# A change to a kernel

A Trainium2 kernel in raw Bass. Each change is traced through the code before it is run; then its result is given, and at the end why.

## The inputs

From the reference program:

~~~python
kernel_name = 'mk_metaformer_d1_conv_nhwc256_391ef7'
~~~

The reference program's inputs, by name, type and shape:

~~~text
x: float32 [4, 64, 64, 256]
L0_ffn_W_gat: float32 [256, 16]
L0_ffn_att_src: float32 [4, 4]
L0_ffn_att_dst: float32 [4, 4]
L0_ffn_b_gat: float32 [16]
L0_ffn_ln_gamma: float32 [16]
L0_ffn_ln_beta: float32 [16]
L0_ffn_W1: float32 [4, 256, 512]
L0_ffn_b1: float32 [4, 512]
L0_ffn_W2: float32 [4, 512, 256]
L0_ffn_b2: float32 [4, 256]
L0_ffn_edge_index: int32 [2, 1048576]
~~~

## The kernel

This version passes the check below. Parts that the changes do not touch are left out, as marked.

~~~python
import numpy as np
import concourse.bass as bass
from concourse import mybir
F32 = mybir.dt.float32
BF16 = mybir.dt.bfloat16
I32 = mybir.dt.int32
ALU = mybir.AluOpType
ACT = mybir.ActivationFunctionType
AX = mybir.AxisListType
P = 128
IMAGES, SIDE, D = 4, 64, 256
M = SIDE * SIDE
TOKENS = IMAGES * M
TILES = TOKENS // P
PAIRS = TILES // 2
PAIRS_OF_IMAGE = M // P // 2
DC = D // P
BANK = 512
CORR_CHUNKS = M // BANK
EXPERTS, HEADS, HID = 4, 4, 512
HC = HID // P
GAT = HEADS * EXPERTS
TAB = HEADS + GAT + HEADS
LN_C_EPS, LN_T_EPS, LN_G_EPS = 1e-6, 1e-5, 1e-5
EDGES = 1048576
ECOLS = EDGES // P
ECHUNK = 512
EQ = 4
CHUNK = EQ * P
MAX_CHUNKS = EDGES // CHUNK + TILES
CHUNK_COLS = (MAX_CHUNKS + 8 + P - 1) // P
# ... lines 32 to 35 left out
MASKED = -1.0e30
SUPER = P
GROUPS = SUPER // 4
# ... lines 39 to 46 stand in the diff
C_BEFORE = C_WINDOW + 2 * P - 1
C_PICK = C_BEFORE + 3 * GROUPS
C_LIFT = C_PICK + GROUPS
C_ALL = C_LIFT + 1
C_NET = C_ALL
WIRES = P
# ... lines 53 to 67 left out
    for at in range(0, WIRES, 2 * p):
# ... lines 69 to 74 left out
TICKS = len(GROUP_STAGES) + 1
# ... lines 76 to 95 left out
def shape_constants():
    c = np.zeros((P, C_TOTAL), np.float32)
    r = np.arange(P)
# ... lines 99 to 105 stand in the diff
    c[:, C_BEFORE:C_BEFORE + 3 * GROUPS] = r[:, None] < 4 * (np.arange(3 * GROUPS) % GROUPS)[None, :]
    g = r[:3 * GROUPS]
# ... lines 108 to 145 left out
class Tally:
    def __init__(self, engine, sem, base=0):
        self.engine, self.sem, self.base, self.n = engine, sem, base, 0
    def mark(self, instruction):
        self.n += 1
        return instruction.then_inc(self.sem, 1)
    def wait(self):
        self.engine.wait_ge(self.sem, self.base + self.n)
    def then(self, instruction):
        self.mark(instruction)
        self.wait()
class Buffers:
    pass
def build(nc, x, w_gat, att_src, att_dst, b_gat, ln_gamma, ln_beta, w1, b1, w2, b2, edges, consts, out):
    sb = nc.alloc_sbuf_tensor
    sem = nc.alloc_semaphore
    def scratch(name, shape, dt=F32):
        return nc.dram_tensor(name, shape, dt, kind="Internal").ap()
    settled = [sem(f"settled_{e}") for e in ("vector", "gpsimd", "sync", "tensor")]
    xnt_d = scratch("xnt_d", [P, DC, TOKENS])
    hk_d = scratch("hk_d", [P, DC, TOKENS])
    x2_d = scratch("x2_d", [TILES, P, D])
    y_d = scratch("y_d", [TILES, P, EXPERTS * D])
    table_d = scratch("table_d", [TOKENS, TAB])
# ... lines 170 to 172 left out
    chunk_tile_d = scratch("chunk_tile_d", [CHUNK_COLS, P], I32)
    loops_d = scratch("loops_d", [1, 2], I32)
# ... lines 175 to 184 stand in the diff
    cst = sb("cst", [P, C_ALL], F32)
    net = sb("net", [P, TICKS, WIRES], F32)
# ... lines 187 to 193 stand in the diff
    psum = nc.alloc_psum_tensor("psum", [P, 8, BANK], F32)
    ident = cst[:, C_IDENT:C_IDENT + P]
    ones = cst[:, C_ONES:C_ONES + P]
    iota = cst[:, C_IOTA:C_IOTA + P]
    def carve(first, shape, dt=F32):
        n = int(np.prod(shape))
        width = n if dt in (F32, I32) else n // 2
        v = arena[:, first:first + width]
        if dt is not F32:
            v = v.bitcast(dt)
        if len(shape) == 2:
            return v.rearrange("p (a b) -> p a b", a=shape[0])
        if len(shape) == 3:
            return v.rearrange("p (a b c) -> p a b c", a=shape[0], b=shape[1])
        return v
    b = Buffers()
    b.arena, b.att_dst, b.att_src, b.b1, b.b1s, b.b2 = (
        arena, att_dst, att_src, b1, b1s, b2)
    b.b2s, b.b_gat, b.carve, b.chunk_tile_d, b.consts, b.counts = (
        b2s, b_gat, carve, chunk_tile_d, consts, counts)
    b.cst, b.edges, b.eps, b.gat, b.gathered_d, b.ident = (
        cst, edges, eps, gat, gathered_d, ident)
    b.iota, b.iota_bf, b.ln_beta, b.ln_gamma, b.loops_d, b.ones = (
        iota, iota_bf, ln_beta, ln_gamma, loops_d, ones)
    b.ones_bf, b.order_bf, b.out_t, b.place_d, b.psum, b.rank_bf = (
        ones_bf, order_bf, out_t, place_d, psum, rank_bf)
    b.sb, b.sem, b.settled, b.sorted_d, b.table_d, b.w1 = (
        sb, sem, settled, sorted_d, table_d, w1)
    b.w1s, b.w2, b.w2s, b.w_gat, b.words_d, b.wtab = (
# ... lines 223 to 229 stand in the diff
    segment_max(nc, b)
# ... lines 231 to 233 left out
def prepare(nc, b):
    sem, carve, psum = b.sem, b.carve, b.psum
    const_in, weight_in = sem("const_in"), sem("weight_in")
    consts_cast = sem("consts_cast")
# ... lines 238 to 243 left out
    xt_out = [sem(f"xt_out{s}") for s in range(2)]
# ... lines 245 to 252 stand in the diff
    hi4 = carve(at + 3072, [ECHUNK], I32)
# ... lines 254 to 259 stand in the diff
    xn = [carve(at + 8704 + 1024 * s, [4, D]) for s in range(2)]
    xt = [b.xnt[:, :, s * 512:s * 512 + 512] for s in range(2)]
# ... lines 262 to 277 left out
    with nc.Block() as block:
        @block.sync
        def _(sp):
            sp.dma_start(b.cst[:], b.consts[:, 0:C_ALL]).then_inc(const_in, 16)
            sp.dma_start(b.net[:].rearrange("p t w -> p (t w)"), b.consts[:, C_NET:]).then_inc(const_in, 16)
            for n, v in enumerate((b.att_src.rearrange("h e -> (h e)"), b.att_dst.rearrange("h e -> (h e)"), b.b_gat,
                                   b.ln_gamma, b.ln_beta)):
                sp.dma_start(b.gat[:, n, :], v.rearrange("(o k) -> o k", o=1).broadcast_to([P, GAT])).then_inc(
# ... lines 286 to 288 left out
            with sp.Fori(0, N_E) as i:
                for s in range(2):
                    sp.wait_ge(edges_read, (i * 2 + s) if s == 0 else i * 2)
                    col = (i * 2 + s) * ECHUNK
# ... lines 293 to 300 stand in the diff
            for s in range(2):
                sp.dma_start(xs[s], x_q[s]).then_inc(x_in[s], 16)
            with sp.Fori(0, N_X) as i:
                for s in range(2):
                    sp.wait_ge(turned_copied, i * 2 + s + 1)
                    tok = (i * 2 + s) * 512
                    sp.dma_start(b.xnt_d[:, :, bass.ds(tok, 512)], xt[s]).then_inc(xt_out[s], 16)
                    sp.dma_start(b.hk_d[:, :, bass.ds(tok, 512)], ht[s]).then_inc(xt_out[s], 16)
# ... lines 309 to 315 stand in the diff
                sp.wait_ge(x_in[s], 16 * (N_X + 1))
        @block.vector
        def _(dve):
            t = Tally(dve, dve_step)
            nc.vector.memset(b.eps[:, 0:1], LN_C_EPS)
            nc.vector.memset(b.eps[:, 1:2], LN_T_EPS)
# ... lines 322 to 340 stand in the diff
                    t = Tally(dve, dve_step, base=k * STEPS + base)
# ... lines 342 to 354 stand in the diff
                        cols = slice(u * 64, u * 64 + 64)
                        nc.vector.tensor_tensor(hot16[h], hi4[:, cols].unsqueeze(2).broadcast_to([P, 64, 16]),
                                                b.iota[:, 0:16].unsqueeze(1).broadcast_to([P, 64, 16]), ALU.is_equal)
                        nc.vector.tensor_tensor(hot8[h], lo3[:, cols].unsqueeze(2).broadcast_to([P, 64, 8]),
                                                     b.iota[:, 0:8].unsqueeze(1).broadcast_to([P, 64, 8]),
                                                     ALU.is_equal).then_inc(hot_ready, 1)
                    dve.wait_ge(hot_used, (k + 1) * SUBS)
                    dve.wait_ge(edges_read, k)
                    nc.vector.tensor_tensor(b.counts[:], b.counts[:], psum[:, 0, 0:64], ALU.add).then_inc(
# ... lines 364 to 366 left out
            with dve.Fori(0, N_X) as i:
                for s in range(2):
# ... lines 369 to 374 left out
                    dve.sem_inc(b.settled[0], 1)
# ... lines 376 to 378 left out
                    nc.vector.tensor_scalar(var, mv[:, s, :, 1], LN_C_EPS, None, ALU.add).then_inc(stats_ready, 1)
# ... lines 380 to 414 left out
        def _(act):
# ... lines 416 to 419 left out
            with act.Fori(0, N_E) as i:
                for s in range(2):
                    k = i * 2 + s
                    act.wait_ge(words_made, k + 1)
                    act.dma_start(b.words_d[:, bass.ds(k * ECHUNK, ECHUNK)], words[:, s, :]).then_inc(word_out[s], 16)
            with act.Fori(0, N_X) as i:
                for s in range(2):
# ... lines 427 to 431 left out
                    for c in range(DC):
                        nc.scalar.activation(xt[s][:, c, :], psum[:, xt_bank[s][c], :], ACT.Copy)
                        last = nc.scalar.activation(ht[s][:, c, :], psum[:, ht_bank[s][c], :], ACT.Copy)
# ... lines 435 to 447 stand in the diff
    digits = carve(at + 3392, [2, P], BF16)
# ... lines 449 to 457 left out
    loops_i = carve(at + 3018, [2], I32)
# ... lines 459 to 470 stand in the diff
    place_made, small_made = sem("place_made"), sem("small_made")
    hot_ready, count_ready, count_copied, base_sum_ready, carry_sum_ready, carry_ready = (
        sem("rank_hot_ready"), sem("count_ready"), sem("count_copied"), sem("base_sum_ready"),
# ... lines 474 to 483 stand in the diff
                                    b.cst[:, C_FOLD:C_FOLD + 16].unsqueeze(2).broadcast_to([P, 16, 8]),
                                    ALU.mult).then_inc(fold_ready, 1)
# ... lines 486 to 491 left out
            nc.vector.tensor_scalar(carry[:, 0, :], starts, float(CHUNK), None, ALU.mult).then_inc(base_ready, 1)
# ... lines 493 to 498 left out
            t.then(nc.vector.tensor_tensor(before, ends.unsqueeze(1).broadcast_to([P, CHUNK_COLS, P]),
                                           b.cst[:, C_CID:C_CID + CHUNK_COLS].unsqueeze(2).broadcast_to(
                                               [P, CHUNK_COLS, P]), ALU.is_le))
            t.then(nc.vector.tensor_reduce(tile_f, before, AX.X, ALU.add))
# ... lines 503 to 512 stand in the diff
                    k = i * 2 + s
                    dve.wait_ge(base_sum_ready, k + 1)
                    t = Tally(dve, digit_step, base=k * 5)
                    t.then(nc.vector.tensor_copy(base_i[0:3 * GROUPS, :], psum[0:3 * GROUPS, 6, 0:P]))
                    for d in range(3):
                        r = slice(d * GROUPS, (d + 1) * GROUPS)
                        t.then(nc.vector.tensor_scalar(digit_i[r, :], base_i[r, :], 8 * d, 255,
# ... lines 520 to 530 stand in the diff
                t.then(nc.vector.tensor_scalar(over, v, BIG, 2.0 * BIG, ALU.is_lt, ALU.mult))
                if n >= 2:
                    dve.wait_ge(place_out[n % 2], 16)
# ... lines 534 to 539 stand in the diff
            nc.tensor.matmul(psum[:, 0, 0:P], b.ones, spread.rearrange("p a c -> p (a c)"), start=True,
                             stop=True).then_inc(totals_ready, 1)
            pe.wait_ge(base_ready, 1)
            def count(slot, g, bank):
                for j in range(4 * g, 4 * g + 4):
# ... lines 545 to 550 stand in the diff
                nc.tensor.matmul(psum[0:3 * GROUPS, 6, 0:P], lies_before, count_bf, start=True, stop=False)
                nc.tensor.matmul(psum[0:3 * GROUPS, 6, 0:P], b.ones[0:1, 0:3 * GROUPS], carry[0:1, s, :], start=False,
# ... lines 553 to 556 left out
            def ranks(k, s, first):
                bases(k, s)
                pe.wait_ge(digit_step, (k + 1) * 5)
                for g in range(GROUPS):
                    hs = hot[s][:, 4 * g:4 * g + 4, :]
                    out = psum[:, g % 4, :]
                    if not first or g >= 4:
                        pe.wait_ge(rank_used, k * GROUPS + (g - 3) if g >= 3 else k * GROUPS - (3 - g))
# ... lines 565 to 567 left out
                    for q in range(3):
                        nc.tensor.matmul(out[:, (q + 1) * P:], b.ones_bf[:],
# ... lines 570 to 596 stand in the diff
            with nc.allow_non_contiguous_dma("a few words"):
                sp.dma_start(b.chunk_tile_d.rearrange("q p -> p q"), tile_i).then_inc(small_out, 16)
            sp.dma_start(b.loops_d[:, :], loops_i[0:1, :]).then_inc(small_out, 16)
            for n in range(4):
                sp.wait_ge(place_made, n + 1)
                sp.dma_start(b.place_d[:, n * quarter:(n + 1) * quarter], place_i[:, n % 2, :]).then_inc(
# ... lines 603 to 606 left out
def pool_rows(nc, b):
    sem, carve, psum, sb = b.sem, b.carve, b.psum, b.sb
# ... lines 609 to 624 left out
    var = sb("var", [P, 2], F32)
    rs = sb("rs", [P, 2], F32)
# ... lines 627 to 633 stand in the diff
    carried = [sem(f"carried{g}") for g in range(2)]
    picked, resid_in, x2_ready, x2_out = sem("picked"), sem("resid_in"), sem("x2_ready"), sem("x2_out")
# ... lines 636 to 650 left out
    STEPS = 8
# ... lines 652 to 657 left out
        at = [min(PER_PAIR * n // FRONT_STEPS, PER_PAIR) for n in (step, step + 1)]
        return [divmod(n, TICKS) for n in range(*at)]
    with nc.Block() as block:
        @block.sync
        def _(sp):
            def load_rows(i):
                sp.dma_start(rows[:], b.xnt_d[:, :, bass.ds(i * (2 * P), 2 * P)]).then_inc(rows_in, 16)
# ... lines 665 to 677 left out
                sp.wait_ge(tn_ready, i + 1)
                sp.dma_start(x2[:], of(x_p, nxt)).then_inc(resid_in, 16)
# ... lines 680 to 685 stand in the diff
            for image in range(1, IMAGES + 1):
                first = PAIRS_OF_IMAGE * (image - 1) - 3 + (image > 1)
# ... lines 688 to 691 left out
                if image < IMAGES:
# ... lines 693 to 695 left out
                    sp.dma_start(b.xnt[:], b.hk_d[:, :, image * M:(image + 1) * M]).then_inc(hk_in, 16)
# ... lines 697 to 704 left out
        def _(pe):
            def front(i, j, t):
                if j == 0 and t == 0:
                    pe.wait_ge(hk_in, (i // PAIRS_OF_IMAGE + 1) * 16)
                    pe.wait_ge(rows_in, (i + 1) * 16)
                for s in range(SLOTS):
                    before = j * TICKS + t
# ... lines 712 to 716 left out
                    flat = z[s][:].rearrange("p n q -> p (n q)")
# ... lines 718 to 748 left out
            def table(i):
# ... lines 750 to 766 left out
            def down(i, e):
                pe.wait_ge(gelu_ready, (i * EXPERTS + (e + 1)) * HC)
# ... lines 769 to 792 left out
            for j in range(ROUNDS):
# ... lines 794 to 799 stand in the diff
            period(PAIRS - 1, False, True)
# ... lines 801 to 806 left out
        def _(dve):
            def residual(i):
# ... lines 809 to 816 left out
                dve.sem_inc(b.settled[0], 1)
# ... lines 818 to 859 left out
        def _(act):
            def front(i, j, t):
                for s in range(SLOTS):
                    act.wait_ge(fe_ready[s], i * PER_PAIR + (j * TICKS + t + 1))
                    bank = psum[:, 2 * s:2 * s + 2, :]
                    flat = z[s][:].rearrange("p n q -> p (n q)").rearrange("p (n q) -> p n q", n=2)
                    if t == 0:
                        last = nc.scalar.activation(flat, bank, ACT.Abs, bias=b.cst[:, C_LIFT:C_LIFT + 1],
                                                    scale=1.0 / D)
                    elif t < TICKS - 1:
                        last = nc.scalar.activation(flat, bank, ACT.Abs)
                    else:
# ... lines 872 to 875 left out
                        last = nc.scalar.activation(fresh_v[:, :, at:at + UNIT_GROUPS * WIRES], bank, ACT.Copy,
                                                    bias=-1.0)
# ... lines 878 to 896 left out
            def table(i):
# ... lines 898 to 962 left out
        def _(pool):
            per_sem = SCAT // SCAT_SEMS
            with pool.Fori(0, ECOLS // SCAT // 2) as i:
                for s in range(2):
# ... lines 967 to 973 left out
                    pool.sem_inc(b.settled[1], 1)
# ... lines 975 to 979 left out
            for k in range(SCAT_SEMS):
                pool.wait_ge(scattered[k], ECOLS // SCAT_SEMS * 16)
# ... lines 982 to 987 left out
def segment_max(nc, b):
    sem, carve, psum = b.sem, b.carve, b.psum
    table = carve(0, [TILES, TAB])
    top = carve(TILES * TAB, [TILES, HEADS])
    at = TILES * (TAB + HEADS)
# ... lines 993 to 997 left out
    low = [carve(at + 16 * s + 8, [EQ], I32) for s in range(2)]
    best = [carve(at + 16 * s + 12, [HEADS]) for s in range(2)]
# ... lines 1000 to 1005 stand in the diff
    source_ready, spread_ready, turned, best_ready, dve_step = (
        sem("source_ready"), sem("spread_ready"), sem("max_turned"), sem("best_ready"), sem("dve_step_max"))
# ... lines 1008 to 1011 left out
    with nc.Block() as block:
        @block.sync
        def _(sp):
            sp.dma_start(tiles_i[0:1, :], b.chunk_tile_d.rearrange("q p -> (q p)").rearrange("(o k) -> o k", o=1)
# ... lines 1016 to 1024 stand in the diff
                    sp.wait_ge(source_ready, i * 2 + (s + 1))
                    sp.dma_start(word[s], chunk(sorted_c, i * 2 + (s + 2))).then_inc(word_in[s], 16)
# ... lines 1027 to 1031 left out
            for s in range(2):
                sp.wait_ge(word_in[s], (pairs + 1) * 16)
                sp.sem_inc(b.settled[2], 1)
                sp.wait_ge(store_out[s], pairs * 16)
                sp.sem_inc(b.settled[2], 1)
        @block.vector
        def _(dve):
            def take_apart(i, s):
                dve.wait_ge(word_in[s], (i + 1) * 16)
                nc.vector.tensor_scalar(source[s], word[s], 8, None, ALU.logical_shift_right)
                nc.vector.tensor_scalar(low[s], word[s], 255, None, ALU.bitwise_and).then_inc(source_ready, 1)
                dve.wait_ge(source_ready, i * 2 + (s + 1))
                nc.vector.tensor_tensor(other[s], b.iota.unsqueeze(1).broadcast_to([P, EQ, P]),
                                        low[s].unsqueeze(2).broadcast_to([P, EQ, P]),
# ... lines 1046 to 1054 stand in the diff
                for s in range(2):
                    for q in range(EQ):
# ... lines 1057 to 1059 left out
                    nc.vector.tensor_tensor(
                        spread[s], other[s].unsqueeze(1).broadcast_to([P, HEADS, EQ, P]),
                        got[s][:, :, 0:HEADS].rearrange("p q h -> p h q").unsqueeze(3).broadcast_to(
                            [P, HEADS, EQ, P]), ALU.add).then_inc(spread_ready, 1)
                    dve.wait_ge(spread_ready, i * 2 + (s + 1))
                    take_apart(i + 1, s)
                for s in range(2):
# ... lines 1067 to 1070 left out
                    dve.wait_ge(best_ready, i * 4 + (2 * s + 2))
                    t = top[:, bass.ds(tile, 1), :].rearrange("p o h -> p (o h)")
# ... lines 1073 to 1079 stand in the diff
                    pe.wait_ge(spread_ready, i * 2 + (s + 1))
                    pe.wait_ge(best_ready, i * 4 + (2 * s - 2 if s else 0))
                    for h in range(HEADS):
                        for q in range(EQ):
                            last = nc.tensor.transpose(psum[:, 4 * s + h, q * P:(q + 1) * P], spread[s][:, h, q, :],
                                                       b.ident)
# ... lines 1086 to 1092 stand in the diff
                    pool.wait_ge(source_ready, i * 2 + (s + 1))
                    pool.wait_ge(spread_ready, (i * 2 + s) if s == 0 else i * 2)
                    pool.wait_ge(store_out[s], i * 16)
                    pool.sem_inc(b.settled[1], 1)
                    for q in range(EQ):
                        pool.indirect_dma_start(
                            out=got[s][:, q, :], out_offset=None, in_=b.table_d[:, :],
                            in_offset=bass.IndirectOffsetOnAxis(ap=source[s][:, q:q + 1], axis=0),
                            bounds_check=TOKENS - 1, oob_is_err=False).then_inc(got_in[s][q], 16)
def segment_sum(nc, b):
    sem, carve, psum = b.sem, b.carve, b.psum
    W = HEADS + GAT
    table = carve(0, [TILES, TAB])
    top = carve(TILES * TAB, [TILES, HEADS])
    at = TILES * (TAB + HEADS)
    sums = carve(at, [TILES, W])
    info = carve(at + TILES * W, [TILES, 2 * HEADS])
# ... lines 1110 to 1113 left out
    raw = carve(at, [TILES, HEADS])
    at += TILES * HEADS
    R = range(SUM_SLOTS)
# ... lines 1117 to 1123 left out
    at += 80 * SUM_SLOTS
    hot = [carve(at + 512 * s, [EQ, P]) for s in R]
# ... lines 1126 to 1137 stand in the diff
    def chunk(view, c):
        return view[bass.ds(c, 1)].rearrange("o p q -> (o p) q")
    def leaky(dve, t, v):
        t.then(nc.vector.scalar_tensor_tensor(v, v, 0.2, v, ALU.mult, ALU.max))
    with nc.Block() as block:
        @block.sync
        def _(sp):
            sp.dma_start(tiles_i[0:1, :], b.chunk_tile_d.rearrange("q p -> (q p)").rearrange("(o k) -> o k", o=1)
                         ).then_inc(setup_in, 16)
            sp.dma_start(loops_i[0:1, :], b.loops_d[:, :]).then_inc(setup_in, 16)
            sp.wait_ge(setup_in, 32)
# ... lines 1149 to 1155 left out
            for s in R:
                sp.wait_ge(chunk_in[s], rounds * 32)
                sp.sem_inc(b.settled[2], 1)
        @block.vector
        def _(dve):
            t = Tally(dve, info_step)
            t.then(nc.vector.tensor_copy(info[:, :, 0:HEADS], table[:, :, HEADS + GAT:]))
# ... lines 1163 to 1169 stand in the diff
                first = i * N
                for s in R:
                    dve.wait_ge(chunk_in[s], (i + 1) * 32)
                    nc.vector.tensor_scalar(low[s], word[s], 255, None, ALU.bitwise_and).then_inc(low_ready, 1)
                for s in R:
                    dve.wait_ge(low_ready, first + (s + 1))
                    dve.wait_ge(summed, first)
                    nc.vector.tensor_tensor(hot[s], b.iota.unsqueeze(1).broadcast_to([P, EQ, P]),
                                            low[s].unsqueeze(2).broadcast_to([P, EQ, P]),
                                            ALU.is_equal).then_inc(hot_ready, 1)
                for s in R:
                    dve.wait_ge(looked_up, first + (s + 1))
# ... lines 1182 to 1186 left out
                for s in R:
                    dve.wait_ge(exp_ready, first + (s + 1))
                    nc.vector.tensor_tensor(
# ... lines 1190 to 1192 left out
                        ALU.mult).then_inc(value_ready, 1)
# ... lines 1194 to 1200 left out
        def _(pe):
# ... lines 1202 to 1204 left out
            with pe.Fori(0, rounds) as i:
                first = i * N
                for s in R:
                    pe.wait_ge(hot_ready, first + (s + 1))
                    pe.wait_ge(copied, first)
# ... lines 1210 to 1212 left out
                for s in R:
                    pe.wait_ge(copied, first + (s + 1))
                    pe.wait_ge(z_step, first * 3)
                    pe.wait_ge(added, first + 1)
# ... lines 1217 to 1222 left out
                for s in R:
                    pe.wait_ge(value_ready, first + (s + 1))
# ... lines 1225 to 1228 left out
        @block.scalar
# ... lines 1230 to 1235 stand in the diff
                    act.wait_ge(turned, first + (s + 1))
                    act.wait_ge(looked_up, first)
                    nc.scalar.activation(hot_t[s].rearrange("p q e -> p (q e)"), psum[:, s, :], ACT.Copy).then_inc(
                        copied, 1)
                for s in R:
                    act.wait_ge(z_step, (first + (s + 1)) * 3)
                    act.wait_ge(summed, first)
                    nc.scalar.activation(value[s][:, :, 0:HEADS], z[s], ACT.Exp).then_inc(exp_ready, 1)
def route(nc, b):
    sem, carve, psum = b.sem, b.carve, b.psum
    W = HEADS + GAT
    table = carve(0, [TILES, TAB])
    at = TILES * (TAB + HEADS)
    sums = carve(at, [TILES, W])
    info = carve(at + TILES * W, [TILES, 2 * HEADS])
# ... lines 1251 to 1330 left out
    sem, carve = b.sem, b.carve
# ... lines 1332 to 1409 left out
~~~

## The check

Each version is built for the chip and then run in the instruction-level simulator with its race detector on. The run must end, and the outputs must be finite and agree with the reference within bounds. A version can fail by a data race, a semaphore race, a deadlock, NaN or inf, wrong values, a read of memory that it has not written, or a refusal by the build. The simulator fills memory that was never written with NaN and refuses most reads of bytes that still belong to an earlier tile.

## Change 1, to the kernel above

~~~diff
--- before.py
+++ after.py
@@ -39,8 +39,11 @@
 SCAT = 128
 SCAT_SEMS = 8
 SUM_SLOTS = 4
+RING_GROUPS, LAG = 4, 2
+HI_AT = 7 * M + M // 2
+LOW_AT = HI_AT + (ECOLS + SUPER) // 2
 C_IDENT, C_RANK, C_ONES, C_IOTA = 0, P, 2 * P, 3 * P
-C_DIAG = 4 * P
+C_DIAG = 5 * P
 C_FOLD = C_DIAG + 64
 C_CID = C_FOLD + 16
 C_WINDOW = C_CID + CHUNK_COLS
@@ -99,7 +102,7 @@
     c[:, C_IDENT:C_IDENT + P] = np.eye(P)
     c[:, C_RANK:C_RANK + P] = (r[:, None] < r[None, :]) + BIG * np.eye(P)
     c[:, C_ONES:C_ONES + P] = 1.0
-    c[:, C_IOTA:C_IOTA + P] = r[None, :]
+    c[:, C_IOTA:C_IOTA + 2 * P] = np.arange(2 * P)[None, :]
     c[:, C_DIAG:C_DIAG + 64] = (r[:, None] // 16) == (np.arange(64)[None, :] // 8)
     c[:, C_FOLD:C_FOLD + 16] = (r[:, None] % 16) == np.arange(16)[None, :]
     c[:, C_WINDOW + P - 1] = 1.0
@@ -175,10 +178,10 @@
     gathered_d = scratch("gathered_d", [CHUNK_COLS * P, P, EQ * TAB])
     x_t = x.rearrange("b h w d -> (b h w) d").rearrange("(t p) d -> t p d", p=P)
     out_t = out.rearrange("b h w d -> (b h w) d").rearrange("(t p) d -> t p d", p=P)
-    arena = sb("arena", [P, 6 * M], F32)
-    xnt = sb("xnt", [P, DC, M], F32)
-    w1s = sb("w1s", [P, EXPERTS, DC, HID], F32)
-    w2s = sb("w2s", [P, EXPERTS, HC, D], F32)
+    arena = sb("arena", [P, 10 * M], F32)
+    xnt = arena[:, 6 * M:8 * M].rearrange("p (c m) -> p c m", c=DC)
+    w1s = arena[:, 8 * M:9 * M].rearrange("p (e c f) -> p e c f", e=EXPERTS, c=DC)
+    w2s = arena[:, 9 * M:10 * M].rearrange("p (e m f) -> p e m f", e=EXPERTS, m=HC)
     b1s = sb("b1s", [P, EXPERTS, HC], F32)
     b2s = sb("b2s", [EXPERTS, D], F32)
     wtab = sb("wtab", [P, DC, TAB], F32)
@@ -187,7 +190,9 @@
     gat = sb("gat", [P, 5, GAT], F32)
     rank_bf = sb("rank_bf", [P, P], BF16)
     ones_bf = sb("ones_bf", [P, P], BF16)
-    iota_bf = sb("iota_bf", [P, P], BF16)
+    iota_bf = sb("iota_bf", [P, 2, P], BF16)
+    many = sb("many", [P, TILES], F32)
+    last_row = sb("last_row", [P, TAB], F32)
     order_bf = sb("order_bf", [P, C_ALL - C_WINDOW], BF16)
     eps = sb("eps", [P, 3], F32)
     counts = sb("counts", [P, 64], F32)
@@ -223,7 +228,7 @@
         w1s, w2, w2s, w_gat, words_d, wtab)
     b.x2_d, b.x_t, b.xnt, b.xnt_d, b.y_d = (
         x2_d, x_t, xnt, xnt_d, y_d)
-    b.hk_d, b.net = hk_d, net
+    b.hk_d, b.net, b.many, b.last_row = hk_d, net, many, last_row
     prepare(nc, b)
     rank(nc, b)
     pool_rows(nc, b)
@@ -245,8 +250,9 @@
     stats_ready, std_ready, normed, turned, turned_copied = (
         sem("stats_ready"), sem("std_ready"), sem("normed"), sem("turned"), sem("turned_copied"))
     dve_step = sem("dve_step_prepare")
-    hi_all = carve(0, [ECOLS + SUPER], BF16)
-    at = (ECOLS + SUPER) // 2
+    hi_all = carve(HI_AT, [ECOLS + SUPER], BF16)
+    low_all = carve(LOW_AT, [ECOLS + SUPER], BF16)
+    at = 0
     src_in = carve(at, [2, ECHUNK], I32)
     dst_in = carve(at + 1024, [2, ECHUNK], I32)
     words = carve(at + 2048, [2, ECHUNK], I32)
@@ -254,6 +260,8 @@
     lo3 = carve(at + 3584, [ECHUNK], I32)
     lo7 = carve(at + 4096, [ECHUNK], I32)
     hi = carve(at + 4608, [ECHUNK], I32)
+    code = carve(at + 13312, [ECHUNK], I32)
+    beyond = carve(at + 13824, [ECHUNK], I32)
     hot16 = [carve(at + 5120 + 512 * s, [64, 16], BF16) for s in range(2)]
     hot8 = [carve(at + 6144 + 256 * s, [64, 8], BF16) for s in range(2)]
     xs = [carve(at + 6656 + 1024 * s, [4, D]) for s in range(2)]
@@ -293,8 +301,6 @@
                     sp.dma_start(src_in[:, s, :], edges_v[0, :, bass.ds(col, ECHUNK)]).then_inc(edge_in[s], 16)
                     sp.dma_start(dst_in[:, s, :], edges_v[1, :, bass.ds(col, ECHUNK)]).then_inc(edge_in[s], 16)
             for e in range(EXPERTS):
-                sp.dma_start(b.w1s[:, e], b.w1[e].rearrange("(c p) f -> p c f", p=P)).then_inc(weight_in, 16)
-                sp.dma_start(b.w2s[:, e], b.w2[e].rearrange("(m p) f -> p m f", p=P)).then_inc(weight_in, 16)
                 with nc.allow_non_contiguous_dma("biases by hidden unit"):
                     sp.dma_start(b.b1s[:, e, :], b.b1[e].rearrange("(m p) -> p m", p=P)).then_inc(weight_in, 16)
             sp.dma_start(b.b2s[:], b.b2[:, :]).then_inc(weight_in, 16)
@@ -309,7 +315,7 @@
                     nxt = ((i * 2 + s + 2) % (TILES // 4))
                     sp.dma_start(xs[s], x_q[bass.ds(nxt, 1)].rearrange("o p q d -> (o p) q d")).then_inc(x_in[s], 16)
             sp.wait_ge(fill_out, 64)
-            sp.wait_ge(weight_in, 16 * (3 * EXPERTS + 1))
+            sp.wait_ge(weight_in, 16 * (EXPERTS + 1))
             for s in range(2):
                 sp.wait_ge(xt_out[s], 32 * N_X)
                 sp.wait_ge(word_out[s], 16 * N_E)
@@ -322,19 +328,21 @@
             nc.vector.memset(b.eps[:, 2:3], LN_G_EPS)
             nc.vector.memset(fill, SENTINEL).then_inc(fill_ready, 1)
             nc.vector.memset(b.counts[:], 0.0)
-            nc.vector.memset(hi_all[:, ECOLS:], 200.0)
+            nc.vector.memset(hi_all[:, ECOLS:], 512.0)
+            nc.vector.memset(low_all[:, ECOLS:], 0.0)
             dve.wait_ge(const_in, 16 * 8)
             nc.vector.tensor_copy(b.rank_bf[:], b.cst[:, C_RANK:C_RANK + P])
             nc.vector.tensor_copy(b.ones_bf[:], b.ones)
             nc.vector.tensor_copy(b.order_bf[:], b.cst[:, C_WINDOW:C_ALL])
-            nc.vector.tensor_copy(b.iota_bf[:], b.iota).then_inc(consts_cast, 1)
+            nc.vector.tensor_copy(b.iota_bf[:].rearrange("p a c -> p (a c)"),
+                                  b.cst[:, C_IOTA:C_IOTA + 2 * P]).then_inc(consts_cast, 1)
             for c in range(DC):
                 for n, at_ in ((0, 0), (1, HEADS + GAT)):
                     t.then(nc.vector.tensor_tensor(tmp[:], b.wtab[:, c, HEADS:HEADS + GAT], b.gat[:, n, :], ALU.mult))
                     t.then(nc.vector.tensor_reduce(b.wtab[:, c, at_:at_ + HEADS],
                                                    tmp[:].rearrange("p (h e) -> p h e", h=HEADS), AX.X, ALU.add))
             base = t.n
-            STEPS = 1
+            STEPS = 5
             with dve.Fori(0, N_E) as i:
                 for s in range(2):
                     k = i * 2 + s
@@ -342,13 +350,18 @@
                     dve.wait_ge(edge_in[s], (i + 1) * 32)
                     dve.wait_ge(word_out[s], i * 16)
                     dst, src = dst_in[:, s, :], src_in[:, s, :]
-                    nc.vector.tensor_scalar(hi4, dst, 10, None, ALU.logical_shift_right)
-                    nc.vector.tensor_scalar(lo3, dst, 7, 7, ALU.logical_shift_right, ALU.bitwise_and)
+                    nc.vector.tensor_scalar(lo7, dst, P - 1, None, ALU.bitwise_and)
                     nc.vector.tensor_scalar(hi, dst, 7, None, ALU.logical_shift_right)
-                    nc.vector.tensor_scalar(lo7, dst, P - 1, None, ALU.bitwise_and)
+                    nc.vector.tensor_scalar(low_all[:, bass.ds(k * ECHUNK, ECHUNK)], lo7, 1.0, None, ALU.add)
                     t.then(nc.vector.tensor_scalar(words[:, s, :], src, float(TOKENS - 1), 256.0, ALU.min, ALU.mult))
-                    nc.vector.tensor_scalar(hi_all[:, bass.ds(k * ECHUNK, ECHUNK)], hi, 200.0, None, ALU.min)
+                    nc.vector.tensor_scalar(beyond, hi, float(TILES), 2.0 * TILES, ALU.is_ge, ALU.mult)
+                    t.then(nc.vector.tensor_scalar(code, src, float(TOKENS - 1), float(TILES), ALU.is_ge, ALU.mult))
+                    t.then(nc.vector.tensor_tensor(code, code, hi, ALU.add))
                     nc.vector.tensor_tensor(words[:, s, :], words[:, s, :], lo7, ALU.bitwise_or).then_inc(words_made, 1)
+                    t.then(nc.vector.tensor_tensor(code, code, beyond, ALU.add))
+                    nc.vector.tensor_scalar(hi_all[:, bass.ds(k * ECHUNK, ECHUNK)], code, 512.0, None, ALU.min)
+                    nc.vector.tensor_scalar(hi4, code, 3, None, ALU.logical_shift_right)
+                    t.then(nc.vector.tensor_scalar(lo3, code, 7, None, ALU.bitwise_and))
                     for u in range(SUBS):
                         h = u % 2
                         dve.wait_ge(hot_used, k * SUBS + max(u - 1, 0))
@@ -435,13 +448,20 @@
                     last.then_inc(turned_copied, 1)
 def rank(nc, b):
     sem, carve, psum = b.sem, b.carve, b.psum
-    hi_all = carve(0, [ECOLS + SUPER], BF16)
-    at = (ECOLS + SUPER) // 2
+    RING = 4 * RING_GROUPS
+    PAIR_OF_HOTS = 2 * SUPER * P
+    flat = b.arena[:].bitcast(BF16)
+    hot = [carve(s * SUPER * P // 2, [SUPER, P], BF16) for s in range(2)]
+    gone = carve(PAIR_OF_HOTS // 2, [RING, P], BF16)
+    steps = carve((PAIR_OF_HOTS + RING * P) // 2, [RING, P], BF16)
+    at = PAIR_OF_HOTS // 2 + RING * P
     places = carve(at, [ECOLS])
     at += ECOLS
-    hot = [carve(at, [SUPER, P], BF16),
-           b.xnt[:].rearrange("p c m -> p (c m)").bitcast(BF16)[:, 0:SUPER * P].rearrange("p (j c) -> p j c", c=P)]
-    at += SUPER * P // 2 - 2048
+    sums_of = [carve(at, [P + 2]), carve(at + 256, [P + 1]), carve(at + 512, [P])]
+    low_s = [carve(at + 768 + P * s, [P]) for s in range(2)]
+    at += 1024 - 2048
+    hi_all = carve(HI_AT, [ECOLS + SUPER], BF16)
+    low_all = carve(LOW_AT, [ECOLS + SUPER], BF16)
     count_bf = carve(at + 3072, [P], BF16)
     base_i = carve(at + 3136, [P], I32)
     digit_i = carve(at + 3264, [P], I32)
@@ -459,12 +479,12 @@
     tile_f = carve(at + 3020, [CHUNK_COLS])
     tile_i = carve(at + 3040, [CHUNK_COLS], I32)
     quarter = ECOLS // 4
-    over = b.xnt[:, 0, 0:quarter]
-    place_i = b.xnt[:, 1, :].bitcast(I32).rearrange("p (s n) -> p s n", s=2)
+    over = carve(0, [quarter])
+    place_i = carve(quarter, [2, quarter], I32)
     window = b.order_bf[:, 0:2 * P - 1]
     lies_before = b.order_bf[:, C_BEFORE - C_WINDOW:C_PICK - C_WINDOW]
     pick = b.order_bf[0:3 * GROUPS, C_PICK - C_WINDOW:C_ALL - C_WINDOW]
-    before = b.xnt[:, 0, :].rearrange("p (a c) -> p a c", c=P)[:, 0:CHUNK_COLS, :]
+    before = carve(0, [CHUNK_COLS, P])
     dve_step, fold_ready, totals_ready, base_ready = (
         sem("dve_step_rank"), sem("fold_ready"), sem("totals_ready"), sem("base_ready"))
     small_out, place_out = sem("small_out"), [sem(f"place_out{s}") for s in range(2)]
@@ -474,10 +494,18 @@
         sem("carry_sum_ready"), sem("carry_ready"))
     digit_step, rank_ready, rank_used = sem("digit_step"), sem("rank_ready"), sem("rank_used")
     SUPERS = ECOLS // SUPER
+    low_copied, step_ready, gone_used, gone_step, many_ready, many_turned = (
+        sem("low_copied"), sem("step_ready"), sem("gone_used"), sem("gone_step"), sem("many_ready"),
+        sem("many_turned"))
+    def hot_pair(slot, j):
+        here, there = slot * SUPER * P + j * P, PAIR_OF_HOTS + (j - 1) % RING * P
+        return flat[:, here:here + 2 * (there - here)].rearrange("p (two c) -> p two c", two=2)[:, :, 0:P]
     with nc.Block() as block:
         @block.vector
         def _(dve):
             t = Tally(dve, dve_step)
+            nc.vector.memset(b.many[:], 0.0)
+            nc.vector.memset(sums_of[0], 0.0)
             t.then(nc.vector.tensor_tensor(masked, b.counts[:], b.cst[:, C_DIAG:C_DIAG + 64], ALU.mult))
             t.then(nc.vector.tensor_reduce(fold, masked.rearrange("p (j l) -> p l j", l=8), AX.X, ALU.add))
             nc.vector.tensor_tensor(spread, fold.unsqueeze(1).broadcast_to([P, 16, 8]),
@@ -503,10 +531,24 @@
             nc.vector.tensor_scalar(tile_i, tile_f, float(TILES - 1), None, ALU.min).then_inc(small_made, 1)
             def one_hot(slot, n, super_):
                 for j in range(4 * n, 4 * n + 4):
-                    last = nc.vector.tensor_scalar(hot[slot][:, j, :], b.iota_bf[:],
-                                                   hi_all[:, bass.ds(super_ * SUPER + j, 1)], None, ALU.is_equal)
+                    tile = hi_all[:, bass.ds(super_ * SUPER + j, 1)]
+                    if slot == 0 and j == 0:
+                        nc.vector.tensor_scalar(hot[slot][:, j, :], b.iota_bf[:, 0, :], tile, None, ALU.is_equal)
+                        last = nc.vector.tensor_scalar(gone[:, (j - 1) % RING, :], b.iota_bf[:, 1, :], tile, None, ALU.is_equal)
+                    else:
+                        last = nc.vector.tensor_scalar(hot_pair(slot, j), b.iota_bf[:], tile, None, ALU.is_equal)
                 last.then_inc(hot_ready, 1)
+            def add_gone(k):
+                dve.wait_ge(gone_used, (k + 1) * GROUPS)
+                t = Tally(dve, gone_step, base=k * 3)
+                sums, first, second = sums_of
+                t.then(nc.vector.tensor_copy(sums[:, 0:P], psum[:, 5, 0:P]))
+                t.then(nc.vector.tensor_tensor(first, sums[:, 0:P + 1], sums[:, 1:P + 2], ALU.subtract))
+                t.then(nc.vector.tensor_tensor(second, first[:, 0:P], first[:, 1:P + 1], ALU.subtract))
+                nc.vector.tensor_tensor(b.many[:], b.many[:], second, ALU.add).then_inc(many_ready, 1)
             for n in range(GROUPS):
+                if n >= RING_GROUPS:
+                    dve.wait_ge(gone_used, n - RING_GROUPS + 1)
                 one_hot(0, n, 0)
             with dve.Fori(0, SUPERS // 2) as i:
                 for s in range(2):
@@ -520,11 +562,14 @@
                                                        ALU.logical_shift_right, ALU.bitwise_and))
                     t.mark(nc.vector.tensor_copy(digits[0:3 * GROUPS, s, :], digit_i[0:3 * GROUPS, :]))
                     for g in range(GROUPS):
+                        dve.wait_ge(gone_used, (k + 1) * GROUPS + g - RING_GROUPS + 1)
                         one_hot(1 - s, g, k + 1)
                         dve.wait_ge(rank_ready, k * GROUPS + g + 1)
                         nc.vector.tensor_reduce(places[:, bass.ds(k * SUPER + g * 4, 4)],
                                                 psum[:, g % 4, :].rearrange("p (q c) -> p q c", c=P), AX.X,
                                                 ALU.max).then_inc(rank_used, 1)
+                        if g == 1:
+                            add_gone(k)
             dve.wait_ge(rank_used, SUPERS * GROUPS)
             for n in range(4):
                 v = places[:, n * quarter:(n + 1) * quarter]
@@ -534,6 +579,8 @@
                 nc.vector.scalar_tensor_tensor(place_i[:, n % 2, :], v, -BIG, over, ALU.add, ALU.add).then_inc(
                     place_made, 1)
                 dve.wait_ge(place_made, n + 1)
+            dve.wait_ge(many_turned, 1)
+            nc.vector.tensor_copy(b.many[:], psum[:, 5, 0:P])
         @block.tensor
         def _(pe):
             pe.wait_ge(fold_ready, 1)
@@ -545,6 +592,15 @@
                     last = nc.tensor.matmul(psum[:, bank, 0:P], window[:, P - 1 - j:2 * P - 1 - j], hot[slot][:, j, :],
                                             start=(j == 0), stop=(j == SUPER - 1))
                 return last
+            def gone_by_token(super_, g, first=False):
+                n = super_ * GROUPS + g
+                pe.wait_ge(step_ready, n + 1)
+                if g == 0 and not first:
+                    pe.wait_ge(gone_step, super_ * 3 - 2)
+                for j in range(4 * g, 4 * g + 4):
+                    last = nc.tensor.matmul(psum[:, 5, 0:P], gone[:, (j - 1) % RING, :], steps[:, j % RING, :],
+                                            start=(j == 0), stop=(j == SUPER - 1))
+                last.then_inc(gone_used, 1)
             def bases(k, s):
                 pe.wait_ge(count_copied, k + 1)
                 pe.wait_ge(carry_ready, k)
@@ -570,27 +626,55 @@
                                          hs[:, q:q + 1, :].broadcast_to([P, 3 - q, P]), start=False, stop=False)
                     nc.tensor.matmul(out, b.rank_bf[:], hs, start=False, stop=True).then_inc(rank_ready, 1)
                     pe.wait_ge(hot_ready, (k + 1) * GROUPS + (g + 1))
-                    last = count(1 - s, g, 4 + (1 - s))
-                last.then_inc(count_ready, 1)
+                    last = count(1 - s, g, 4)
+                    if g == GROUPS - 1:
+                        last.then_inc(count_ready, 1)
+                    if g >= LAG:
+                        gone_by_token(k + 1, g - LAG)
+                for g in range(GROUPS - LAG, GROUPS):
+                    gone_by_token(k + 1, g)
             for g in range(GROUPS):
                 pe.wait_ge(hot_ready, g + 1)
                 last = count(0, g, 4)
-            last.then_inc(count_ready, 1)
+                if g == GROUPS - 1:
+                    last.then_inc(count_ready, 1)
+                if g >= LAG:
+                    gone_by_token(0, g - LAG, True)
+            for g in range(GROUPS - LAG, GROUPS):
+                gone_by_token(0, g, True)
             ranks(0, 0, True)
             ranks(1, 1, False)
             with pe.Fori(1, SUPERS // 2) as i:
                 for s in range(2):
                     ranks(i * 2 + s, s, False)
+            pe.wait_ge(many_ready, SUPERS)
+            nc.tensor.transpose(psum[:, 5, 0:P], b.many[:], b.ident).then_inc(many_turned, 1)
         @block.scalar
         def _(act):
+            def steps_of(super_, s):
+                if not isinstance(super_, int):
+                    act.wait_ge(step_ready, super_ * GROUPS)
+                nc.scalar.activation(low_s[s], low_all[:, bass.ds(super_ * SUPER, SUPER)], ACT.Copy).then_inc(
+                    low_copied, 1)
+                act.wait_ge(low_copied, super_ + 1)
+                for g in range(GROUPS):
+                    n = super_ * GROUPS + g
+                    if not (isinstance(n, int) and n < RING_GROUPS):
+                        act.wait_ge(gone_used, n - (RING_GROUPS - 1))
+                    for j in range(4 * g, 4 * g + 4):
+                        last = nc.scalar.activation(steps[:, j % RING, :], b.iota, ACT.Relu,
+                                                    bias=low_s[s][:, j:j + 1], scale=-1.0)
+                    last.then_inc(step_ready, 1)
+            steps_of(0, 0)
             with act.Fori(0, SUPERS // 2) as i:
                 for s in range(2):
                     k = i * 2 + s
                     act.wait_ge(count_ready, k + 1)
                     act.wait_ge(carry_sum_ready, k)
-                    nc.scalar.activation(count_bf, psum[:, 4 + s, 0:P], ACT.Copy).then_inc(count_copied, 1)
+                    nc.scalar.activation(count_bf, psum[:, 4, 0:P], ACT.Copy).then_inc(count_copied, 1)
                     act.wait_ge(carry_sum_ready, k + 1)
                     nc.scalar.activation(carry[0:1, 1 - s, :], psum[0:1, 7, 0:P], ACT.Copy).then_inc(carry_ready, 1)
+                    steps_of(k + 1, 1 - s)
         @block.sync
         def _(sp):
             sp.wait_ge(small_made, 1)
@@ -627,7 +711,7 @@
     rt = sb("rt", [P, 2], F32)
     word_s = sb("word_s", [P, 2, SCAT], I32)
     place_s = sb("place_s", [P, 2, SCAT], I32)
-    hk_in, rows_in = sem("hk_in"), sem("rows_in")
+    hk_in, rows_in, weight_in = sem("hk_in"), sem("rows_in"), sem("ffn_weight_in")
     fe_ready = [sem(f"fe_ready{s}") for s in range(SLOTS)]
     fe_copied = [sem(f"fe_copied{s}") for s in range(SLOTS)]
     sorted_ = [sem(f"sorted{g}") for g in range(2)]
@@ -680,6 +764,9 @@
             sp.dma_start(b.xnt[:], b.hk_d[:, :, 0:M]).then_inc(hk_in, 16)
             load_rows(0)
             sp.dma_start(x2[:], of(x_p, 0)).then_inc(resid_in, 16)
+            for e in range(EXPERTS):
+                sp.dma_start(b.w1s[:, e], b.w1[e].rearrange("(c p) f -> p c f", p=P)).then_inc(weight_in, 16)
+                sp.dma_start(b.w2s[:, e], b.w2[e].rearrange("(m p) f -> p m f", p=P)).then_inc(weight_in, 16)
             for i in range(2):
                 first_stages_done(i)
                 load_rows(i + 1)
@@ -794,6 +881,7 @@
                 for t in range(TICKS):
                     front(0, j, t)
             period(0, True, False)
+            pe.wait_ge(weight_in, 32 * EXPERTS)
             period(1, True, True)
             with pe.Fori(2, PAIRS - 1) as i:
                 period(i, True, True)
@@ -1000,6 +1088,9 @@
     got = [carve(at + 32 + 96 * s, [EQ, TAB]) for s in range(2)]
     other = [carve(at + 224 + 512 * s, [EQ, P]) for s in range(2)]
     spread = [carve(at + 1248 + 2048 * s, [HEADS, EQ, P]) for s in range(2)]
+    none = carve(at + 1248 + 4096, [TILES])
+    counted = carve(at + 1248 + 4096 + TILES, [TILES, HEADS])
+    counted_step = sem("max_counted_step")
     setup_in, word_in, store_out = (sem("max_setup_in"), [sem(f"word_in{s}") for s in range(2)],
                                     [sem(f"gathered_out{s}") for s in range(2)])
     got_in = [[sem(f"got_in{s}_{q}") for q in range(EQ)] for s in range(2)]
@@ -1016,9 +1107,10 @@
                          ).then_inc(setup_in, 16)
             sp.dma_start(loops_i[0:1, :], b.loops_d[:, :]).then_inc(setup_in, 16)
             sp.dma_start(table, b.table_d.rearrange("(t p) f -> p t f", p=P)).then_inc(setup_in, 16)
+            sp.dma_start(b.last_row[:], b.table_d[TOKENS - 1:TOKENS, :].broadcast_to([P, TAB])).then_inc(setup_in, 16)
             for s in range(2):
                 sp.dma_start(word[s], sorted_c[s]).then_inc(word_in[s], 16)
-            sp.wait_ge(setup_in, 48)
+            sp.wait_ge(setup_in, 64)
             pairs = sp.value_load(loops_i[0:1, 0:1], min_val=1, max_val=MOST_PAIRS)
             with sp.Fori(0, pairs) as i:
                 for s in range(2):
@@ -1046,9 +1138,14 @@
                                         ALU.not_equal).then_inc(dve_step, 1)
                 dve.wait_ge(dve_step, (i * 2 + s) * 2 + 1)
                 nc.vector.tensor_scalar(other[s], other[s], MASKED, None, ALU.mult).then_inc(dve_step, 1)
-            dve.wait_ge(setup_in, 48)
+            dve.wait_ge(setup_in, 64)
             pairs = dve.value_load(loops_i[0:1, 0:1], min_val=1, max_val=MOST_PAIRS)
-            nc.vector.tensor_copy(top, table[:, :, 0:HEADS]).then_inc(best_ready, 1)
+            t = Tally(dve, counted_step)
+            t.then(nc.vector.tensor_scalar(none, b.many[:], 0.0, MASKED, ALU.is_equal, ALU.mult))
+            t.then(nc.vector.tensor_tensor(counted, none.unsqueeze(2).broadcast_to([P, TILES, HEADS]),
+                                           b.last_row[:, 0:HEADS].unsqueeze(1).broadcast_to([P, TILES, HEADS]),
+                                           ALU.add))
+            nc.vector.tensor_tensor(top, counted, table[:, :, 0:HEADS], ALU.max).then_inc(best_ready, 1)
             for s in range(2):
                 take_apart(0, s)
             with dve.Fori(0, pairs) as i:
@@ -1073,7 +1170,7 @@
                     nc.vector.tensor_tensor(t, t, best[s], ALU.max).then_inc(best_ready, 1)
         @block.tensor
         def _(pe):
-            pe.wait_ge(setup_in, 48)
+            pe.wait_ge(setup_in, 64)
             pairs = pe.value_load(loops_i[0:1, 0:1], min_val=1, max_val=MOST_PAIRS)
             with pe.Fori(0, pairs) as i:
                 for s in range(2):
@@ -1086,7 +1183,7 @@
                     last.then_inc(turned, 1)
         @block.gpsimd
         def _(pool):
-            pool.wait_ge(setup_in, 48)
+            pool.wait_ge(setup_in, 64)
             pairs = pool.value_load(loops_i[0:1, 0:1], min_val=1, max_val=MOST_PAIRS)
             with pool.Fori(0, pairs) as i:
                 for s in range(2):
@@ -1126,12 +1223,15 @@
     at += 512 * SUM_SLOTS
     hot_t = [carve(at + 512 * s, [EQ, P]) for s in R]
     at += 512 * SUM_SLOTS
+    less = carve(at, [TILES, HEADS])
+    at += TILES * HEADS
     assert at <= 6 * M
     sem_ = lambda n: sem("sum_" + n)
     setup_in, chunk_in = sem_("setup_in"), [sem_(f"chunk_in{s}") for s in R]
     info_step, low_ready, hot_ready, turned, copied, looked_up, z_step, exp_ready, value_ready, summed, added = (
         sem_("info_step"), sem_("low_ready"), sem_("hot_ready"), sem_("turned"), sem_("copied"), sem_("looked_up"),
         sem_("z_step"), sem_("exp_ready"), sem_("value_ready"), sem_("summed"), sem_("added"))
+    counted_exp = sem_("counted_exp")
     sorted_c = b.sorted_d.rearrange("(c p q) o -> c p (q o)", p=P, q=EQ)
     N = SUM_SLOTS
     MOST = (MAX_CHUNKS + N) // N
@@ -1163,7 +1263,21 @@
             t.then(nc.vector.tensor_tensor(raw, top, info[:, :, 0:HEADS], ALU.add))
             leaky(dve, t, raw)
             t.then(nc.vector.tensor_copy(info[:, :, HEADS:], raw))
-            nc.vector.memset(sums, 0.0).then_inc(added, 1)
+            t.then(nc.vector.tensor_tensor(less, info[:, :, 0:HEADS],
+                                           b.last_row[:, 0:HEADS].unsqueeze(1).broadcast_to([P, TILES, HEADS]),
+                                           ALU.add))
+            leaky(dve, t, less)
+            t.then(nc.vector.tensor_tensor(less, less, raw, ALU.subtract))
+            t.then(nc.vector.tensor_scalar(less, less, 0.0, None, ALU.min))
+            dve.wait_ge(counted_exp, 1)
+            t.then(nc.vector.tensor_tensor(sums[:, :, 0:HEADS], less,
+                                           b.many[:].unsqueeze(2).broadcast_to([P, TILES, HEADS]), ALU.mult))
+            for h in range(HEADS):
+                for e in range(EXPERTS):
+                    f = HEADS + h * EXPERTS + e
+                    last = nc.vector.tensor_scalar(sums[:, :, f], sums[:, :, h], b.last_row[:, f:f + 1], None,
+                                                   ALU.mult)
+            last.then_inc(added, 1)
             dve.wait_ge(setup_in, 32)
             rounds = dve.value_load(loops_i[0:1, 1:2], min_val=1, max_val=MOST)
             with dve.Fori(0, rounds) as i:
@@ -1230,6 +1344,8 @@
         def _(act):
             act.wait_ge(setup_in, 32)
             rounds = act.value_load(loops_i[0:1, 1:2], min_val=1, max_val=MOST)
+            act.wait_ge(info_step, 8)
+            nc.scalar.activation(less, less, ACT.Exp).then_inc(counted_exp, 1)
             with act.Fori(0, rounds) as i:
                 first = i * N
                 for s in R:
~~~

### Trace

1. Hunks in order.
- Constants: RING_GROUPS 4, LAG 2, HI_AT = 30720, LOW_AT = 34880. The iota grows to 256 columns and C_DIAG moves to 5*P.
- Buffers: the arena becomes 10*M words, with xnt, w1s and w2s as views of it. iota_bf doubles, and many and last_row are new.
- prepare: hi_all moves and low_all, code and beyond are new. The weight loads leave, weight_in falls to 16*(EXPERTS+1), and STEPS goes 1 to 5.
- rank: new layout, a gone/steps ring, PSUM bank 5 for the gone sums, bank 4 for every count, and six semaphores.
- pool_rows: the weights load there, under ffn_weight_in.
- segment_max: last_row is loaded, setup_in becomes 64, and top has a new start value.
- segment_sum: less, counted_exp and a new start value for sums.

2. Space. The old arena, xnt, w1s and w2s held 6M+2M+M+M = 10M words, which is the new arena. The growth is 512 B (cst), 256 B (iota_bf), 512 B (many) and 96 B (last_row). The total rests on left-out lines, and the growth is small.

3. Arena map in prepare. xnt covers words 24576 to 32768. xt takes columns 0 to 1023 of each half, ending at 29696. hi_all is 30720 to 34880 and low_all is 34880 to 39040, under 40960. ht stands in left-out lines. Both arrays overlap w1s and w2s, whose loads now run only after rank.

4. Arena map in rank. hot[0] is 0..8192, hot[1] 8192..16384, gone 16384..17408, steps 17408..18432 and places 18432..26624. sums_of and low_s end at 27648, and `at` becomes 25600. loops_i is at 28618, tile_f at 28620..28638, tile_i at 28640, count_bf at 28672 and digits at 28992. No printed carve overlaps another or reaches 30720.

5. Is hot_pair's access pattern legal? In bf16 elements, slot 0, j=1 has here 128 and there 32768, a step of 32640. At j=16, here is 2048 and there 34688, again 32640. Slot 0, j=0 would need 34688, beyond a signed 16-bit step, and is split into two instructions. Slot 1, j=127 steps 1920. The largest slice end is below 81920. The step is inside a partition, as the Trainium skill's SBUF page demands of later dimensions.

6. Ring reuse. Group g writes gone slots 4g-1..4g+2 mod 16, so group n meets only n-4. DVE at group n waits `gone_used, n - RING_GROUPS + 1`, that is n-3, meaning group n-4 was consumed. In the loop the wait is (k+1)*32+g-3, the same rule. The scalar engine uses n-3 as well. PE issues the gone matmul of g-4 by its own g-2, which needs DVE no further than g-2 and `step_ready` for g-4, whose own ring wait is for group g-8, so there is no cycle. For the first trip, DVE at n=4 needs gone_used 1. PE gives it after hot_ready 3 and step_ready 1, and neither needs n=4.

7. Bank 5. add_gone(k) waits gone_used (k+1)*32 and reads the bank. PE starts super k+1 there only after `gone_step, super_ * 3 - 2` = 3k+1, which is that copy's increment. For k=0 it is 1 and for k=63 it is 190. DVE reaches add_gone at g==1, while PE needs hot_ready of g=2 before it waits, so nothing blocks. many_ready ends at 64 = SUPERS, and the transpose then lands in bank 5. Bank 4: bases(k) waits count_copied k+1 before the next count starts.

8. low_s. `act.wait_ge(step_ready, super_ * GROUPS)` covers the overwrite and `low_copied` covers the read. Super 64 reads columns 8192..8319, which are memset to 0.

9. Does the tail overwrite hot[0] while PE reads it? over and place_i cover words 0..6144, which is j 0..95. The last rank_ready follows count g=30 on PE, and only count g=31 (j 124..127, words 7936 up) may be open. They are disjoint.

10. Arithmetic. steps = relu(lo+1-c), whose second difference is 1 only at c = lo. sums has 130 columns, the last two zero. Bf16 holds 0..256 exactly, and an invalid dst gives a code of at least 384, which matches nothing. hi4 = code>>3 is at least 16 for removed edges, so counts agree with the one-hots.

11. prepare's vector loop, instruction by instruction:
`nc.vector.tensor_scalar(lo7, dst, P - 1, None, ALU.bitwise_and)`
`nc.vector.tensor_scalar(hi, dst, 7, ...)`
`nc.vector.tensor_scalar(low_all[...], lo7, 1.0, None, ALU.add)`
The first `t.then` comes after these three. Does anything order the lo7 write before the read by low_all? No increment sits on the lo7 write and no wait stands between. Before the change, lo7 was read only by the bitwise_or, after the words `t.then`. The Trainium skill's VectorE page says the pipeline flush does not make a same-engine read-after-write safe. It also says that one intervening op, here hi, removed the stale read in measurement, but that is timing and not an edge for a detector. segment_sum waits `low_ready` for its own vector writes even with three instructions between, so this code treats the wait as needed. The suspicion stays open, from k=0 on.

12. The rest of that block. words, code, code+hi, code+beyond and lo3 are five steps, so STEPS = 5. beyond and hi are read after a `t.then`. hi4 is covered by lo3's wait before the hot16 reads.

13. pool_rows: eight loads give 128 = 32*EXPERTS, waited before period(1), the first call with a true last argument. Its body is left out.

14. segment_max: four setup loads give 64, and every printed waiter is updated. none, counted and top are separated by `t.then`. many equal to 0 gives MASKED, so the last row is ignored there.

15. segment_sum: the info steps are copy, raw, leaky, copy, less, leaky, subtract, min = 8, matching `act.wait_ge(info_step, 8)`. DVE waits counted_exp before reading less. The sums columns f = HEADS+h*EXPERTS+e match the table layout, and added still reaches 1.

16. Weighing. The ring, the banks and the arithmetic close. The one access without an ordering line is low_all's read of lo7, met in the first trip of the first block. With the detector on, a reported data race there is the likeliest first failure. If the detector accepts program order on VectorE past one instruction, the version should pass. The next riskiest access would then be bank 5's restart, closed by the gone_step wait.

Verdict before the run: it fails with a data race (chance of passing: 38 in 100).

### Result

The version failed with a data race.

~~~text
RaceCondition: Single-core race (core 0)
READ(arena) without proper synchronization with prior op WRITE(arena) which is DVE instruction #20, but this READ is only synchronized with DVE instructions through #19.
Prior Instruction I-194 : DVE TensorScalarPtr wait:S[word_out0]>=R[DVE_tmp_191] out=[dt.int32@arena_set+4096:[[40960, 128], [1, 512]]] in=[dt.int32@arena_set+1024:[[40960, 128], [1, 512]], 127] op0=AluOpType.bitwise_and reverse0=False op1=AluOpType.bypass reverse1=False apply_transpose=False is_tensor_scalar_addr=False is_scalar_tensor_tensor=False is_tensor_tensor_scan=False negate_second_output=False 
Current Instruction I-206 : DVE TensorScalarPtr out=[dt.bfloat16@arena_set:R[DVE_tmp_204][[81920, 128], [1, 512]]] in=[dt.int32@arena_set+4096:[[40960, 128], [1, 512]], 1] op0=AluOpType.add reverse0=False op1=AluOpType.bypass reverse1=False apply_transpose=False is_tensor_scalar_addr=False is_scalar_tensor_tensor=False is_tensor_tensor_scan=False negate_second_output=False 
~~~

## Trying a fix

Step 11 named this access: I-194, DVE instruction #20, writes `lo7` (arena byte 4096 onwards per the output pattern), and I-206 reads it for `low_all` with synchronization only through #19. The read needs the `words` step's `t.then` before it; no other printed place repeats the slip.

~~~diff
--- before.py
+++ after.py
@@ -353,6 +353,6 @@
                     nc.vector.tensor_scalar(lo7, dst, P - 1, None, ALU.bitwise_and)
                     nc.vector.tensor_scalar(hi, dst, 7, None, ALU.logical_shift_right)
+                    t.then(nc.vector.tensor_scalar(words[:, s, :], src, float(TOKENS - 1), 256.0, ALU.min, ALU.mult))
                     nc.vector.tensor_scalar(low_all[:, bass.ds(k * ECHUNK, ECHUNK)], lo7, 1.0, None, ALU.add)
-                    t.then(nc.vector.tensor_scalar(words[:, s, :], src, float(TOKENS - 1), 256.0, ALU.min, ALU.mult))
                     nc.vector.tensor_scalar(beyond, hi, float(TILES), 2.0 * TILES, ALU.is_ge, ALU.mult)
                     t.then(nc.vector.tensor_scalar(code, src, float(TOKENS - 1), float(TILES), ALU.is_ge, ALU.mult))
~~~

The wait on the `words` step follows the `lo7` write on the same engine, so it covers that write before `low_all` reads it. The read is itself followed by four `t.then` steps before `lo7` is rewritten. `STEPS` stays 5 and no buffer changes. The remaining risk is a second fault that this early stop hid, likely in the ring of `rank` or in an overlap with a left-out carve. Chance of passing: 73 in 100.

The patched version passed the check.

The pass confirms that the `words` wait orders `low_all`'s read; the patched version was not run on a chip. The swap cures the fault, with no wait added and `STEPS` still 5; it gives up no part of the change, and the printed code shows no other place to mend. "arena byte 4096" is false: `lo7` is `carve(at + 4096, ...)` with `at = 0` in 4-byte words, so the offset is word 4096, byte 16384.

## Why change 1 failed

The rule comes from the message: a VectorE read must be synchronized with the earlier VectorE write, and program order is not enough. In the passing kernel `lo7` was read only by the `bitwise_or` into `words`, after the `t.then` on `words`; the new reader stood ahead of that wait.

The Trainium skill's VectorE page agrees that the flush makes no such read safe, but it reports that one intervening DVE op removed the stale read in measurement. `hi` is such an op, so a chip was likely unharmed. This pair was not run on a chip, and the measurement is no guarantee.

The trace in hindsight. Step 11 decided it, and step 16 rightly placed the fault in the first trip.

Step 3 is false in "Both arrays overlap w1s and w2s": `hi_all` is 30720 to 34880 and `w2s` starts at 36864, so `hi_all` overlaps `xnt` and `w1s`, while `low_all` overlaps both weight arrays. Step 4 is false in "No printed carve overlaps another": `before` (words 0 to 2304), `over` and `place_i` (together 0 to 6144) all lie in `hot[0]`, and are kept apart from it only by when they are used, as step 9 argues for the last two; `before` overlaps `over` and `place_i` as well. Its "or reaches 30720" is false of `hi_all` and `low_all`, which `rank` carves from 30720 up. The outcome is unaffected by either.

The failure settles step 16's doubt: the detector does not accept program order on VectorE past one instruction. Steps 2, 3 and 13 rested partly on left-out lines, as they say. The ring, bank 5 and the new start values lay beyond the first stop; the patched version ran through them and passed, which agrees with steps 6, 7, 14 and 15.

To carry over. When a change adds a reader of a VectorE scratch tile or reorders its writers, find the increment and wait that stand between the write and the new first read. A wait that protected the old reader may come too late for the new one.
